# A change to a kernel

A Trainium2 kernel in raw Bass. Each change is traced through the code before it is run; then its result is given, and at the end why.

## The inputs

From the reference program:

~~~python
kernel_name = 'mk_gnn_ffn_d2_gnn_r8_8fb75c'
~~~

The reference program's inputs, by name, type and shape:

~~~text
x: float32 [1250, 512]
src: int32 [20000]
dst: int32 [20000]
edge_weight: float32 [20000]
L0_gnn_eps: float32 []
L0_gnn_W1: float32 [512, 1024]
L0_gnn_b1: float32 [1024]
L0_gnn_g1: float32 [1024]
L0_gnn_be1: float32 [1024]
L0_gnn_W2: float32 [1024, 512]
L0_gnn_b2: float32 [512]
L0_gnn_g2: float32 [512]
L0_gnn_be2: float32 [512]
L0_ffn_gate_w: float32 [1, 512, 8]
L0_ffn_experts: float32 [8, 512, 512]
L1_gnn_weight: float32 [512, 512]
L1_ffn_rw: float32 [7, 512]
L1_ffn_rb: float32 [7]
L1_ffn_w1: float32 [8, 512, 2048]
L1_ffn_b1: float32 [8, 2048]
L1_ffn_w2: float32 [8, 2048, 512]
L1_ffn_b2: float32 [8, 512]
~~~

## The kernel

This version passes the check below. Parts that the changes do not touch are left out, as marked.

~~~python
from contextlib import ExitStack
import numpy as np
import concourse.bass as bass
from concourse import mybir
F32 = mybir.dt.float32
F32R = mybir.dt.float32r
F16 = mybir.dt.float16
BF16 = mybir.dt.bfloat16
I32 = mybir.dt.int32
ACT = mybir.ActivationFunctionType
ALU = mybir.AluOpType
X = mybir.AxisListType.X
N = 1250
D = 512
TR = 125
NT = N // TR
# ... lines 17 to 27 left out
SLOTS = 2
# ... lines 29 to 37 left out
NE = 8
TOP = N // NE
PLACES = 160
NP = NE * PLACES
CH = PLACES // 2
NG = NP // 128
# ... lines 44 to 55 left out
DG_TOP, DG_STEP, DG_FIRST, DG_END = 0, 8, 16, 18
# ... lines 57 to 62 left out
C_SEL = C_W2K + NW
C_Q = C_SEL + 2 * SLOTS
C_G = C_Q + 128
C_TOKEN = C_G + NG
C_END = C_TOKEN + 2 * NT
def shape_constants():
# ... lines 69 to 83 left out
    c[:, C_SEL:C_Q] = (2 * p[:, None, None] + np.arange(2)[:, None] - np.arange(SLOTS)).reshape(128, 2 * SLOTS)
# ... lines 85 to 89 left out
    c[:, C_Q:C_G] = np.arange(128)
    c[:, C_G:C_TOKEN] = np.arange(NG)
    token = TR * np.arange(NT)[None] + p[:, None]
    c[:, C_TOKEN:] = np.stack([token // 128 * 128, token % 128], 2).reshape(128, 2 * NT)
    digits = np.zeros((128, DG_END), np.float32)
    tried = np.zeros((128, len(SHIFTS) + 1), np.float32)
    for r, s in enumerate(SHIFTS):
# ... lines 97 to 99 left out
        digits[:, DG_TOP + r] = np.where(used, TOP, 2 * N)
    for r in range(len(SHIFTS)):
        digits[:, DG_STEP + r] = (0 if r == HIGH - 1 else tried[:, r + 1]) - tried[:, r]
    digits[:, DG_FIRST] = tried[:, 0]
    digits[:, DG_FIRST + 1] = tried[:, HIGH]
    return c, digits
# ... lines 106 to 124 left out
class Steps:
    def __init__(self, semaphore):
        self.engine, self.semaphore, self.n = None, semaphore, 0
    def on(self, engine):
        self.engine = engine
        return self
    def mark(self, ins):
        ins.then_inc(self.semaphore, 1)
        self.n += 1
        return self.n
    def wait(self, n=None):
        self.engine.wait_ge(self.semaphore, self.n if n is None else n)
    def then(self, ins):
        n = self.mark(ins)
        self.wait()
        return n
# ... lines 141 to 145 left out
def phase_adjacency(nc, sem, g):
    RING = 3
    LOAD = 5
    room = Room(nc, g.scratch_at)
# ... lines 150 to 169 left out
    room = Room(nc, CUT_END)
# ... lines 171 to 177 left out
    at = Record()
# ... lines 179 to 208 left out
    later_loads = [
        (g.digits[:, :], g.bits_d), (g.eps0[:, :], g.gnn0_eps.partition_broadcast(128)),
# ... lines 211 to 247 left out
    with nc.Block() as block:
        @block.sync
        def _(sp):
# ... lines 251 to 253 left out
            sp.dma_start(g.edge_consts[:, :], g.consts_d[:, C_COL:C_Q]).then_inc(tables_loaded, 16)
# ... lines 255 to 262 left out
        def _(v):
            s = g.steps.on(v)
# ... lines 265 to 268 left out
            s.then(v.tensor_scalar(win_i[:, :], raw_i[:, 1, :], float(WIN_MUL), 0.0, ALU.mult, ALU.add))
# ... lines 270 to 278 left out
            s.then(v.tensor_scalar(scaled_i[:, :], raw_i[:, 0, :], float(SRC_MUL), float(16 << SRC_SHIFT),
                                   ALU.mult, ALU.add))
            s.then(v.tensor_single_scalar(high_i[:, :], scaled_i[:, :], SRC_SHIFT, ALU.logical_shift_right))
            s.mark(v.scalar_tensor_tensor(out=keylow[:, 1, :], in0=high_i[:, :], scalar=-float(TR),
                                          in1=raw_i[:, 0, :], op0=ALU.mult, op1=ALU.add))
            s.then(v.scalar_tensor_tensor(out=part_key[:, :], in0=win_i[:, :], scalar=float(KEY - WIN),
                                          in1=raw_i[:, 1, :], op0=ALU.mult, op1=ALU.add))
            at.keyed = s.mark(v.scalar_tensor_tensor(out=keylow[:, 0, :], in0=high_i[:, :], scalar=float(WIN),
# ... lines 287 to 290 left out
            s.then(v.tensor_scalar(meets1[:, :], ext[:, 0], g.rowno[0:NW, :], None, ALU.is_le))
# ... lines 292 to 299 left out
            s.then(v.tensor_scalar(lohi[:, 0:1], ends[:, 0:1], 256.0, float(NB - 1), ALU.add, ALU.min))
            at.diag = s.mark(v.tensor_scalar(diag[:, :], g.ident[0:NW, 0:NW], lohi[:, 0:1], None, ALU.mult))
            at.span = s.mark(v.scalar_tensor_tensor(out=span[:, :], in0=lohi[:, 1:2], scalar=-float(SLOTS),
# ... lines 303 to 305 left out
            at.chosen = s.mark(v.tensor_tensor(
                chosen[:, :, :, :].rearrange("q h u w -> q (h u) w"),
                g.psum[0:EQ, 2, 0:NW].unsqueeze(1).to_broadcast(shape),
                g.slot_at[0:EQ, :].unsqueeze(2).to_broadcast(shape), ALU.is_equal))
# ... lines 310 to 316 left out
            m, need = v.alloc_register("more_made_blocks"), v.alloc_register("more_used_needed")
# ... lines 318 to 323 left out
            for n in range(NSETS):
# ... lines 325 to 331 left out
                v.tensor_tensor(L[:, n % RING, 0:pairs], g.lows[0:EB, :].unsqueeze(1).to_broadcast(shape),
                                g.pair_low[:, windows, :].rearrange("p w u -> p (w u)").unsqueeze(2).to_broadcast(shape),
                                ALU.is_equal).then_inc(low_made, 1)
                if n == 0:
                    v.wait_ge(turned, KEY_PICKED)
                    s.then(v.tensor_tensor(g.pair_key[:, :, :].rearrange("p w u -> p u w"),
                                           picked(PICK_KEY).rearrange("p (u w) -> p u w", u=SLOTS),
                                           g.w2k[0:EB, :].unsqueeze(1).to_broadcast([EB, SLOTS, NW]), ALU.subtract))
# ... lines 340 to 342 left out
                v.tensor_tensor(E[:, n % RING, 0:pairs], g.columns[0:EB, :].unsqueeze(1).to_broadcast(shape),
                                g.pair_key[:, windows, :].rearrange("p w u -> p (w u)").unsqueeze(2).to_broadcast(shape),
                                ALU.is_equal).then_inc(column_made, 1)
                v.reg_mov(need, m)
                with v.Fori(0, extra[n % LOAD]) as k:
                    lo = load_first(v, first, n)
                    v.wait_ge(more_used, v.snap(need))
                    for j in range(pairs // SLOTS):
                        b = lo[j] + k
                        v.tensor_scalar(L_more[:, n % 2, j, :], g.lows[0:EB, :],
                                        g.by_block[:, 1, bass.ds(b + SLOTS, 1)], None, ALU.is_equal)
                        ins = v.tensor_scalar(E_more[:, n % 2, j, :], g.columns[0:EB, :],
                                              float(KEY * (n * SET + j + 1)),
                                              g.by_block[:, 0, bass.ds(b + SLOTS, 1)], ALU.add, ALU.is_equal)
                    ins.then_inc(more_made, 1)
                    v.reg_add(m, m, 1)
                    v.reg_add(need, m, 1)
# ... lines 360 to 388 left out
        def _(t):
            t.sem_inc(more_used, 2)
            t.sem_inc(drained, 2 * RING)
            t.wait_ge(g.steps.semaphore, at.spread)
# ... lines 393 to 397 left out
            t.wait_ge(g.steps.semaphore, at.keyed)
# ... lines 399 to 405 left out
            t.wait_ge(g.steps.semaphore, at.diag)
            t.matmul(g.psum[0:EQ, 2, 0:NW], g.ones[0:NW, 0:EQ], diag[:, :],
                     start=True, stop=True).then_inc(turned, 1)
            t.wait_ge(g.steps.semaphore, at.span)
            t.transpose(g.psum[0:1, ROWS, 0:NW], lohi[:, 0:1], g.ident[0:NW, 0:NW])
            t.transpose(g.psum[0:1, ROWS, NW:2 * NW], span[:, :], g.ident[0:NW, 0:NW]).then_inc(turned, 1)
            t.wait_ge(g.steps.semaphore, at.chosen)
# ... lines 413 to 417 left out
            t.wait_ge(g.steps.semaphore, at.blocks)
# ... lines 419 to 421 left out
            for n in range(NSETS):
# ... lines 423 to 429 left out
                if n in TILE_SET:
                    i = TILE_SET[n]
                    if i == 0:
                        t.wait_ge(g.steps.semaphore, at.vecs)
# ... lines 434 to 492 left out
        def _(a):
# ... lines 494 to 501 left out
            a.wait_ge(g.steps.semaphore, at.blocks)
# ... lines 503 to 597 left out
def phase_gnn0(nc, sem, g):
# ... lines 599 to 601 left out
    at = A1_END + A0_BYTES
# ... lines 603 to 608 left out
    room = Room(nc, A1_END + 2 * COLS)
# ... lines 610 to 654 left out
    with nc.Block() as block:
# ... lines 656 to 669 left out
        def _(q):
# ... lines 671 to 674 left out
            q.tensor_tensor(g.gate_part[:, :, :], by_tile, g.rstd[:, :].unsqueeze(2).to_broadcast(shape),
                            ALU.mult).then_inc(gate_step, 1)
            q.tensor_tensor(g.gate_base[:, :, :], g.shift[:, :].unsqueeze(2).to_broadcast(shape),
                            gate_sum.unsqueeze(1).to_broadcast(shape), ALU.mult).then_inc(gate_step, 1)
# ... lines 679 to 810 left out
        def _(v):
            s = g.steps.on(v)
# ... lines 813 to 877 left out
            for i in range(2):
                cut2(i)
            norm1(KH0 - 1)
            for i in range(2, len(order2)):
                cut2(i)
            for b, (lo, hi) in enumerate(BLOCKS):
                for d in range(KD):
                    v.wait_ge(m2_drained, KD * b + d + 1)
                    made = s.mark(v.bn_stats(bn.stats[:, d * 3 + b, :], g.yT[:, d, lo:hi]))
                    if b == 2 and d:
                        s.wait(made - 1 if d == 1 else made - 2)
                        s.mark(v.bn_aggr(bn.mv4[:, d - 1, :], bn.stats[:, 3 * d - 3:3 * d, :]))
            s.wait(made)
            s.then(v.bn_aggr(bn.mv4[:, KD - 1, :], bn.stats[:, 3 * KD - 3:3 * KD, :]))
            bn_scale_shift(v, s, g, m2_var, m2_dev, 1, bn.mv4[:, :, 0], bn.mv4[:, :, 1], g.b2v[:, :], g.g2v[:, :],
                           g.be2v[:, :], bn.scale[:, 0:KD], None,
                           [bn.a[:, 0:KD], bn.b[:, 0:KD], bn.c[:, 0:KD], bn.d[:, 0:KD]])
            v.tensor_tensor(bn.shift[:, 0:KD], bn.b[:, 0:KD], g.be2v[:, :], ALU.add).then_inc(m2_scaled, 1)
def turn_y(g):
    def produce(t, i, out):
        for d in range(KD):
            ins = t.transpose(out[:, d * 128:(d + 1) * 128], g.yT[:, d, i * TR:(i + 1) * TR], g.ident[:, :])
        return ins
    return produce
def project(g):
    def produce(t, i, out):
        c = slice(i * TR, (i + 1) * TR)
        for k in range(KD):
            ins = cut_products(t, out, (g.gthi[:, k, c], g.gtlo[:, k, c]),
                               (g.WThi[:, k, :], g.WTlo[:, k, :]), k == 0, k == KD - 1)
        return ins
    return produce
def turn_groups():
    return [(t, c, min(4, NT - c)) for t in range(NT) for c in range(t, NT, 4)]
TURNS = len(turn_groups())
TURNS_IN_SINKHORN = SINKHORN + 2
assert TURNS == TURNS_IN_SINKHORN + len(SHIFTS)
def turn_bank(i):
    return 2 * (i % 3) if i < TURNS_IN_SINKHORN else 5
def turn_tensor(t, g, turned, moved, i):
    r, c0, n = turn_groups()[i]
    if i >= TURNS_IN_SINKHORN:
        t.wait_ge(moved, 2 * i)
    elif i >= 3:
        t.wait_ge(moved, 2 * (i - 2))
    for j in range(n):
        t.transpose(g.psum[0:TR, turn_bank(i), j * TR:(j + 1) * TR],
                    g.A1T[0:TR, c0 + j, r * TR:(r + 1) * TR], g.ident[0:TR, 0:TR])
        ins = t.transpose(g.psum[0:TR, turn_bank(i) + 1, j * TR:(j + 1) * TR],
                          g.A1T[0:TR, r, (c0 + j) * TR:(c0 + j + 1) * TR], g.ident[0:TR, 0:TR])
    ins.then_inc(turned, 1)
def turn_scalar(a, g, turned, moved, i):
    r, c0, n = turn_groups()[i]
    a.wait_ge(turned, i + 1)
    a.activation(g.A1T[0:TR, r, c0 * TR:(c0 + n) * TR], g.psum[0:TR, turn_bank(i), 0:n * TR],
                 ACT.Copy).then_inc(moved, 1)
    a.wait_ge(moved, 2 * i + 1)
    a.activation(g.A1T[0:TR, c0:c0 + n, r * TR:(r + 1) * TR],
                 g.psum[0:TR, turn_bank(i) + 1, 0:n * TR].rearrange("p (c w) -> p c w", c=n),
                 ACT.Copy).then_inc(moved, 1)
def phase_route(nc, sem, g, produce, rows):
    room = Room(nc, g.route_at)
    gT = g.gT
    P16 = room("plan_sixteen_times", [TR, NT, NE, 16], F32)
    above_c = room("above_candidate", [128, N], F32)
    assert room.next <= g.route_end
    room = Room(nc, g.route_at2)
    gates = room("gates", [TR, NT, NE], F32)
    gate_shift = room("gate_shift", [TR, NT, NE], F32)
    tables = room("place_tables", [128, C_END - C_Q], F32)
    tables16 = room("place_tables_bf16", [128, C_TOKEN - C_Q], BF16)
    hot_place = room("place_onehot", [TR, NT, 128], BF16)
    hot_group = room("group_onehot", [TR, NT, NG], BF16)
    token_part = room("token_by_group", [TR, NT, NG, 2], BF16)
    token = room("token_of_place_f32", [128, NG], F32)
    place_i = room("place_i", [TR, NT], I32)
    digits_i = room("place_digits_i", [TR, 2, NT], I32)
    digits = room("place_digits", [TR, 2, NT], BF16)
    plan = room("plan", [TR, NT, NE], F32)
    rank, chosen = (room(name, [TR, NE, NT], F32) for name in ("rank", "chosen"))
# ... lines 958 to 963 stand in the diff
    rcol = small("rcol", [TR, NE], F32)
    rowsum = small("rowsum", [TR, NT], F32)
    rrow = small("rrow", [TR, NT], F32)
    bits = small("threshold_bits", [128, 1], I32)
    low_bits = small("threshold_low_bits", [128, 1], I32)
    cand = small("candidate_bits", [128, 1], I32)
    count = small("count", [128, 1], F32)
    enough = small("enough", [128, 1], BF16)
    diag = small("threshold_diag", [128, NE], F32)
    need = small("need", [TR, NE], F32)
    place = small("place", [TR, NT], F32)
    is_out = small("is_out", [TR, NT], F32)
    at = Record()
    at.tried = [None] * len(SHIFTS)
    produced = sem("c_produced")
    added = sem("c_added")
    stats = g.norm.next_rows()
    normed = sem("c_normed")
    gated = sem("r_gated")
    copied = sem("r_copied")
    to_sum = sem("r_to_sum")
    moved = sem("r_moved")
    to_count = sem("r_to_count")
    counted = sem("r_counted")
    back = sem("r_back")
    applied = sem("r_applied")
    turned_a = sem("r_turned_a")
# ... lines 991 to 996 stand in the diff
    by_expert = plan[:, :, :].rearrange("p t e -> p e t")
    def flat(ap):
        return ap.rearrange("p e t -> p (e t)")
    def make_bf16(v, s):
        for to, of in ((ident16, g.ident), (ones16, g.ones), (blk16, g.blk16)):
            s.mark(v.tensor_copy(to[:, :], of))
        s.mark(v.tensor_tensor(upto16[:, :], g.upto, g.ones, ALU.subtract))
        at.steps_made = s.mark(v.tensor_copy(step16[:, :], g.digits[:, DG_STEP:DG_END]))
    with nc.Block() as block:
        @block.vector
        def _(v):
            s = g.steps.on(v)
            lo, hi = BLOCKS[0]
            for d in range(KD // 2, KD):
                at.scaled = s.mark(v.tensor_scalar(g.yT[:, d, lo:hi], g.yT[:, d, lo:hi], g.bn.scale[:, d:d + 1],
                                                   g.bn.shift[:, d:d + 1], ALU.mult, ALU.add))
            for d in range(KD // 2, KD):
                s.wait(at.scaled - (KD - 1 - d))
                at.applied = s.mark(v.tensor_scalar(g.yT[:, d, lo:hi], g.yT[:, d, lo:hi], 0.0, None, ALU.max))
            make_bf16(v, s)
            norm = NormSteps(v, s, g, stats)
            for i in range(NT + NormSteps.LAG):
                if i < NT:
                    v.wait_ge(produced, i + 1)
                    v.tensor_tensor(g.x_rows[:, i, :], g.x_rows[:, i, :], g.psum[0:TR, i % 4, :],
                                    ALU.add).then_inc(added, 1)
                    v.wait_ge(added, i + 1)
                else:
                    if i == NT + 1:
                        v.wait_ge(moved, 1)
                        s.mark(v.tensor_tensor(gates[:, :, :], g.gate_base[:, :, :],
                                               g.psum[0:TR, 7, 0:NT * NE].rearrange("p (t e) -> p t e", t=NT), ALU.add))
                norm.step(i)
            def cut_rest(e, i):
                half = slice(i % 2 * 256, (i % 2 + 1) * 256)
                v.wait_ge(w_hi, KD * e + i // 2 + 1)
                v.tensor_tensor((g.ewlo0, g.ewlo1)[e][:, i // 2, half], g.eraw[:, e, i // 2, half],
                                (g.ewhi0, g.ewhi1)[e][:, i // 2, half].bitcast(F32), ALU.subtract).then_inc(w_lo, 1)
            shape = [TR, NT, NE]
            v.wait_ge(stats.ready, stats.after(NT - 1))
            s.wait()
            s.mark(v.tensor_tensor(gates[:, :, :], gates[:, :, :], g.rstd[:, :].unsqueeze(2).to_broadcast(shape),
                                   ALU.mult))
            s.then(v.tensor_tensor(gate_shift[:, :, :], g.shift[:, :].unsqueeze(2).to_broadcast(shape),
                                   g.x_gates[:, NT * NE:(NT + 1) * NE].unsqueeze(1).to_broadcast(shape), ALU.mult))
            s.then(v.tensor_tensor(gates[:, :, :], gates[:, :, :], gate_shift[:, :, :], ALU.add))
            s.then(v.tensor_scalar(plan[:, :, :], gates[:, :, :], FLOOR, None, ALU.max))
            for i in range(SINKHORN):
                v.tensor_reduce(colsum[:, :], by_expert, X, ALU.add).then_inc(to_sum, 1)
                cut_rest(0, i)
                v.wait_ge(moved, i + 2)
                s.then(v.reciprocal(rcol[:, :], g.psum[0:TR, 6, 0:NE]))
                s.then(v.tensor_tensor(plan[:, :, :], plan[:, :, :], rcol[:, :].unsqueeze(1).to_broadcast([TR, NT, NE]),
                                       ALU.mult))
                s.then(v.tensor_reduce(rowsum[:, :], plan[:, :, :], X, ALU.add))
                s.then(v.reciprocal(rrow[:, :], rowsum[:, :]))
                s.then(v.tensor_tensor(plan[:, :, :], plan[:, :, :], rrow[:, :].unsqueeze(2).to_broadcast([TR, NT, NE]),
                                       ALU.mult))
            at.planned = s.mark(v.tensor_copy(P16[:, :, :, :], plan[:, :, :].unsqueeze(3).to_broadcast(
                [TR, NT, NE, 16])))
            v.wait_ge(moved, SINKHORN + 2)
            for r, shift in enumerate(SHIFTS):
                if r:
                    v.wait_ge(counted, r)
                if r < HIGH:
                    at.tried[r] = s.then(v.tensor_copy(cand[:, :], g.psum[:, 7, 16:17]))
                else:
                    if r == HIGH:
                        s.mark(v.tensor_copy(bits[:, :], g.psum[:, 7, 16:17]))
                    at.tried[r] = s.then(v.tensor_copy(low_bits[:, :], g.psum[:, 7, 17:18]))
                    s.then(v.tensor_tensor(cand[:, :], bits[:, :], low_bits[:, :], ALU.bitwise_or))
                s.then(v.tensor_scalar(above_c[:, :].rearrange("p (b c) -> p b c", b=5), V, cand[:, :].bitcast(F32),
                                       0.0, ALU.is_ge, ALU.add, accum_out=count[:, :]))
                v.tensor_scalar(enough[:, :], count[:, :], g.digits[:, DG_TOP + r:DG_TOP + r + 1], float(2**shift),
                                ALU.is_ge, ALU.mult).then_inc(to_count, 1)
                cut_rest(1, r)
            v.wait_ge(counted, len(SHIFTS))
            s.then(v.tensor_copy(low_bits[:, :], g.psum[:, 7, 17:18]))
            s.then(v.tensor_tensor(bits[:, :], bits[:, :], low_bits[:, :], ALU.bitwise_or))
# ... lines 1076 to 1126 stand in the diff
        @block.tensor
        def _(t):
            def gate_part(j):
                b, d = divmod(j, KD)
                lo, hi = BLOCKS[b]
                ins = t.matmul(g.psum[0:NE, 4 + b, 0:hi - lo], g.gate[:, d, :], g.yT[:, d, lo:hi],
                               start=d == 0, stop=d == KD - 1)
                if d == KD - 1:
                    ins.then_inc(gated, 1)
            def gate_turn(b):
                t.wait_ge(copied, b + 1)
                for i in ((0, 1, 2), (3, 4, 5), (6, 7, 8, 9))[b]:
                    ins = t.transpose(g.psum[0:TR, 7, i * NE:(i + 1) * NE], gT[:, i * TR:(i + 1) * TR],
                                      g.ident[0:NE, 0:NE])
                return ins
            for i in range(NT):
                if i == 0:
                    t.wait_ge(g.steps.semaphore, at.applied)
                    t.wait_ge(applied, 2)
                elif i in (3, 6):
                    t.wait_ge(applied, 2 + KD * (i // 3))
                if i >= 4:
                    t.wait_ge(added, i - 3)
                produce(t, i, g.psum[0:TR, i % 4, :]).then_inc(produced, 1)
                if 3 <= i < 9:
                    gate_part(2 * i - 6)
                    gate_part(2 * i - 5)
            gate_turn(0)
            gate_turn(1)
            gate_turn(2).then_inc(moved, 1)
            t.wait_ge(added, NT)
            turn_tensor(t, g, turned_a, moved_a, 0)
            for i in range(SINKHORN):
                t.wait_ge(to_sum, i + 1)
                t.matmul(g.psum[0:TR, 6, 0:NE], g.ones[0:TR, 0:TR], colsum[:, :], start=True,
                         stop=True).then_inc(moved, 1)
                turn_tensor(t, g, turned_a, moved_a, 1 + i)
            turn_tensor(t, g, turned_a, moved_a, 1 + SINKHORN)
            t.wait_ge(g.steps.semaphore, at.steps_made)
            for c in range(2):
                t.matmul(g.psum[:, 7, 16 + c:17 + c], ident16[:, :],
                         step16[:, DG_FIRST - DG_STEP + c:DG_FIRST - DG_STEP + c + 1], start=c == 0, stop=False,
                         skip_group_check=True)
            t.wait_ge(g.steps.semaphore, at.planned)
            t.wait_ge(moved_a, 2 * TURNS_IN_SINKHORN)
            for i in range(NT):
                ins = t.transpose(g.psum[:, i // 2, i % 2 * TR:(i % 2 + 1) * TR],
                                  P16[:, i, :, :].rearrange("p e c -> p (e c)"), g.ident[0:TR, 0:TR])
            ins.then_inc(moved, 1)
            for r in range(len(SHIFTS)):
                column = g.psum[:, 7, 16:17] if r < HIGH else g.psum[:, 7, 17:18]
                t.wait_ge(g.steps.semaphore, at.tried[r])
                t.matmul(column, ident16[:, :], step16[:, r:r + 1], start=False, stop=False, skip_group_check=True)
                turn_tensor(t, g, turned_a, moved_a, TURNS_IN_SINKHORN + r)
                t.wait_ge(to_count, r + 1)
                t.matmul(column, blk16[:, :], enough[:, :], start=False, stop=True,
                         skip_group_check=True).then_inc(counted, 1)
            def over_tokens(bank, weights, of):
                return t.matmul(g.psum[0:TR, bank, 0:NE * NT], weights[0:TR, 0:TR], flat(of[:, :, :]), start=True,
# ... lines 1186 to 1201 stand in the diff
        @block.scalar
        def _(a):
            def apply(b, d):
                lo, hi = BLOCKS[b]
                a.activation(g.yT[:, d, lo:hi], g.yT[:, d, lo:hi], ACT.Relu, bias=g.bn.shift[:, d:d + 1],
                             scale=g.bn.scale[:, d:d + 1]).then_inc(applied, 1)
            def cut_w(e, k):
                a.wait_ge(g.w_loaded[e], 16)
                a.activation((g.ewhi0, g.ewhi1)[e][:, k, :], g.eraw[:, e, k, :], ACT.Copy).then_inc(w_hi, 1)
            for d in range(KD // 2):
                apply(0, d)
            for d in range(KD):
                apply(1, d)
            for i in range(NT + 2):
                j = i - 2
                if i < NT:
                    deviation(a, g, stats, i)
                if i in (1, 2):
                    apply(2, 2 * i - 2)
                    apply(2, 2 * i - 1)
                if 0 <= j < NT:
                    a.wait_ge(stats.ready, stats.after(j))
                    norm_rows(a, g, rows, j).then_inc(normed, 1)
                if i in (3, 5, 7):
                    b = (i - 3) // 2
                    lo, hi = BLOCKS[b]
                    a.wait_ge(gated, b + 1)
                    a.activation(gT[:, lo:hi], g.psum[0:NE, 4 + b, 0:hi - lo], ACT.Copy).then_inc(copied, 1)
            for i in range(TURNS):
                turn_scalar(a, g, turned_a, moved_a, i)
                if i < 2 * KD:
                    cut_w(i // KD, i % KD)
        @block.gpsimd
# ... lines 1235 to 1240 stand in the diff
                sp.dma_start(g.eraw[:, e], g.experts[e].rearrange("(k p) d -> p k d", p=128)).then_inc(
                    g.w_loaded[e], 16)
            sp.dma_start(tables[:, :], g.consts_d[:, C_Q:C_END]).then_inc(tables_in, 16)
            for t in range(NT):
                sp.wait_ge(normed, t + 1)
                sp.dma_start(g.c_d[t * TR:(t + 1) * TR, :], g.c_rows[:, t, :]).then_inc(g.c_stored, 16)
            for e in range(2):
                sp.wait_ge(w_lo, len(SHIFTS) * (e + 1))
                sp.dma_start(g.eraw[:, e], g.experts[e + 2].rearrange("(k p) d -> p k d", p=128)).then_inc(
                    g.w_loaded[e], 16)
class Gather1:
    RING = 3
    EARLY = 3
    def __init__(self, sem, g):
        self.g = g
        self.hi_cut = sem("g1_hi")
        self.lo_cut = sem("g1_lo")
        self.used = sem("g1_used")
        self.summed = sem("g1_summed")
        self.t_hi = sem("g1_thi")
        self.t_lo = sem("g1_tlo")
        both = [(b, k) for k in range(NT - 2) for b in range(2)]
        self.order = both + [(b, k) for b in range(2) for k in (NT - 2, NT - 1)] + [(2, k) for k in range(NT)]
    def chunks_behind(self, k):
        return range(2 * k + 1, 2 * k + 3) if k >= 1 else ()
    def scalar_chunk(self, a, i):
        g, (b, k) = self.g, self.order[i]
        lo, hi = BLOCKS[b]
        if i >= self.RING:
            a.wait_ge(self.used, i - self.RING + 1)
        a.activation(g.a1hi[:, i % self.RING, 0:hi - lo], g.A1T[0:TR, k, lo:hi], ACT.Copy).then_inc(self.hi_cut, 1)
    def scalar_drain(self, a, b):
        g, (lo, hi) = self.g, BLOCKS[b]
        a.wait_ge(self.summed, b + 1)
        for d in range(KD):
            a.activation(g.gthi[:, d, lo:hi], g.psum[:, b % 2 * 4 + d, 0:hi - lo], ACT.Copy).then_inc(self.t_hi, 1)
    def scalar_rest(self, a):
        self.scalar_drain(a, 0)
        for i in range(2 * NT + 1, 3 * NT):
            if i == 2 * NT + 2:
                self.scalar_drain(a, 1)
            self.scalar_chunk(a, i)
    def vector_chunk(self, v, i):
        g, (b, k) = self.g, self.order[i]
        lo, hi = BLOCKS[b]
        v.wait_ge(self.hi_cut, i + 1)
        v.tensor_tensor(g.a1lo[:, i % self.RING, 0:hi - lo], g.A1T[0:TR, k, lo:hi],
                        g.a1hi[:, i % self.RING, 0:hi - lo].bitcast(F32), ALU.subtract).then_inc(self.lo_cut, 1)
    def vector_drain(self, v, b):
        g, (lo, hi) = self.g, BLOCKS[b]
        for d in range(KD):
            v.wait_ge(self.t_hi, b * KD + d + 1)
            v.tensor_tensor(g.gtlo[:, d, lo:hi], g.psum[:, b % 2 * 4 + d, 0:hi - lo],
                            g.gthi[:, d, lo:hi].bitcast(F32), ALU.subtract).then_inc(self.t_lo, 1)
    def vector_rest(self, v):
        self.vector_drain(v, 0)
        for i in range(2 * NT + 1, 3 * NT):
            if i == 2 * NT + 2:
                self.vector_drain(v, 1)
            self.vector_chunk(v, i)
    def tensor(self, t, rows_hi, rows_lo):
        g = self.g
        for i, (b, k) in enumerate(self.order):
            lo, hi = BLOCKS[b]
            moving = (g.a1hi[:, i % self.RING, 0:hi - lo], g.a1lo[:, i % self.RING, 0:hi - lo])
            def out(d):
                return g.psum[:, b % 2 * 4 + d, 0:hi - lo]
            def rows(part, d):
                return part[:, k, d * 128:(d + 1) * 128]
            if b == 2 and k == 0:
                t.wait_ge(self.t_lo, KD)
            t.wait_ge(self.lo_cut, i + 1)
            if i == 0:
                t.wait_ge(rows_hi, 1)
                for d in range(KD):
                    t.matmul(out(d), rows(g.r1hi, d), moving[0], start=True, stop=False)
                    t.matmul(out(d), rows(g.r1hi, d), moving[1], start=False, stop=False)
                t.wait_ge(rows_lo, 1)
                for d in range(KD):
                    ins = t.matmul(out(d), rows(g.r1lo, d), moving[0], start=False, stop=False)
# ... lines 1321 to 1329 left out
def phase_experts(nc, sem, g):
# ... lines 1331 to 1342 left out
    back = [sem(f"x_back{i}") for i in range(NG // 2 + 1)]
# ... lines 1344 to 1357 left out
    with nc.Block() as block:
        @block.gpsimd
        def _(q):
            q.wait_ge(g.c_stored, 16 * NT)
            for i in range(NG):
                q.indirect_dma_start(g.g_rows[:, i, :], None, g.c_d[:, :],
                                     bass.IndirectOffsetOnAxis(ap=g.token_of[:, i:i + 1], axis=0),
                                     bounds_check=N - 1, oob_is_err=False).then_inc(back[arrival(i)], 16)
            for i in range(4):
                q.wait_ge(stored[i], 16 * 4)
            q.wait_ge(x_lo, NG)
            for t in range(NT):
                q.indirect_dma_start(g.fetched_rows[:, t, :], None, g.results_d[:, :],
                                     bass.IndirectOffsetOnAxis(ap=g.place_from[:, t:t + 1], axis=0),
                                     bounds_check=NP - 1, oob_is_err=False).then_inc(fetched[fetch_of[t]], 16)
        @block.sync
        def _(sp):
            for c in range(2 * NE):
# ... lines 1376 to 1380 left out
                if c == NG:
                    sp.wait_ge(x_lo, NG)
# ... lines 1383 to 1386 left out
        def _(a):
# ... lines 1388 to 1397 left out
            for e in range(NE):
                if 1 <= e < NE - 1:
                    cut_w(e + 1)
                for h in range(2):
# ... lines 1402 to 1406 left out
                    if c + 2 < NG:
# ... lines 1408 to 1431 left out
        def _(v):
# ... lines 1433 to 1437 left out
            s = g.steps.on(v)
# ... lines 1439 to 1445 left out
            for e in range(NE):
                if 1 <= e < NE - 1:
                    cut_w(e + 1)
                for i in (2 * e + 2, 2 * e + 3):
                    if i < NG:
# ... lines 1451 to 1485 left out
        def _(t):
            def turn_x(i):
                t.wait_ge(back[arrival(i)], 16 if i < 2 else 32)
# ... lines 1489 to 1496 left out
            for e in range(NE):
# ... lines 1498 to 1500 left out
                for h in range(2):
# ... lines 1502 to 1511 left out
                    if c + 2 < NG:
# ... lines 1513 to 1525 left out
FORMS = 20
WFORMS = 18
def tree_buffers(nc, g, low, middle, high):
    room = Room(nc, low)
# ... lines 1530 to 1535 left out
    room.next = max(room.next, over.next)
# ... lines 1537 to 1545 left out
        at = room.next
        lo = room(f"w1_forms_lo{n}", [128, WFORMS, 128], F32R)
        return hi, lo, Room(nc, at)(f"w1_forms{n}", [128, WFORMS, 128], F32)
    room = Room(nc, middle)
# ... lines 1550 to 1557 left out
    room = Room(nc, high)
# ... lines 1559 to 1572 left out
def phase_tree(nc, sem, g, produce, rows):
# ... lines 1574 to 1607 left out
    active = sem("t_active")
# ... lines 1609 to 1668 left out
        for lo, hi in ((0, EVEN_ROWS), (EVEN_ROWS, TR)):
# ... lines 1670 to 1681 left out
    def form_high(i, j):
        half = FORMS // 2
        return g.xhi_first[:, i:j, :] if i < half else g.xhi_late[:, i - half:j - half, :]
    with nc.Block() as block:
# ... lines 1686 to 1721 left out
        def _(q):
# ... lines 1723 to 1758 left out
            q.tensor_tensor(g.pairs[:, :, :].rearrange("p t (n b) -> p t n b", n=2),
                            g.branch[:, :, :, 0:1].to_broadcast([TR, NT, 2, 2]), by_node[:, :, 1:3, :],
                            ALU.mult).then_inc(leaf_step, 1)
            q.wait_ge(leaf_step, 1)
            q.tensor_tensor(g.leaf[:, :, :].rearrange("p t (n b) -> p t n b", n=4),
                            g.pairs[:, :, :].unsqueeze(3).to_broadcast([TR, NT, 4, 2]), by_node[:, :, 3:7, :],
# ... lines 1765 to 1768 left out
        def _(a):
# ... lines 1770 to 1822 left out
            def gelu(G, which, b, j):
                to = slot_of(hid, G, b, j)
                a.wait_ge(mixed, summed(G, which))
                a.activation(to, to, ACT.Gelu, bias=bias(G, j)).then_inc(active, 1)
            def gelu_10(G):
                a.wait_ge(product, made(G, "A6"))
                wait_block_free(a, G, 2)
                a.activation(slot_of(hid, G, 2, 1), g.psum[:, B1, 0:width(2)], ACT.Gelu,
                             bias=bias(G, 1)).then_inc(active, 1)
            def high(G, b, j):
                a.wait_ge(active, activated(G, b, j))
# ... lines 1834 to 1840 left out
            def gelu_plain(b, j):
                a.wait_ge(opened, 2 * b + j + 1)
                a.activation(slot_of(hid, 0, b, j), g.psum[:, PLAIN_BANK[b][j], 0:width(b)], ACT.Gelu,
                             bias=bias(0, j)).then_inc(active, 1)
# ... lines 1845 to 1910 left out
        def _(t):
# ... lines 1912 to 1955 left out
            def first_layer(G):
# ... lines 1957 to 1963 left out
                if G == 1:
                    t.wait_ge(active, activated(0, 2, 0))
# ... lines 1966 to 1968 left out
                if G == 1:
                    t.wait_ge(active, activated(0, 2, 1))
# ... lines 1971 to 1973 left out
                if G > 1:
                    t.wait_ge(active, activated(G - 1, 2, 1))
# ... lines 1976 to 2041 left out
            t.wait_ge(active, activated(0, 0, 0))
# ... lines 2043 to 2045 left out
            t.wait_ge(active, activated(0, 0, 1))
# ... lines 2047 to 2062 left out
        def _(v):
# ... lines 2064 to 2172 left out
            s = g.steps.on(v)
# ... lines 2174 to 2314 left out
def gnn_ffn_kernel(nc, x, src, dst, edge_weight, gnn0_eps, gnn0_W1, gnn0_b1, gnn0_g1, gnn0_be1, gnn0_W2,
                   gnn0_b2, gnn0_g2, gnn0_be2, gate_w, experts, gnn1_weight, rw, rb, w1, b1, w2, b2,
                   consts_d, bits_d, out):
    with ExitStack() as ctx:
        def sem(name):
            return ctx.enter_context(nc.semaphore(name))
# ... lines 2321 to 2327 left out
        g.psum = ctx.enter_context(nc.psum_tensor("psum", [128, 8, 512], F32))
        g.x_loaded, g.W2_loaded = sem("x_loaded"), sem("W2_loaded")
        g.steps = Steps(sem("vector_steps"))
# ... lines 2331 to 2339 left out
        g.place0 = g.small[:, C_PLACE:C_PLACE + NE]
# ... lines 2341 to 2343 left out
        g.digits = keep("digits", [128, DG_END], F32)
# ... lines 2345 to 2359 left out
        g.token_of = keep("token_of_place", [128, NG], I32)
        g.place_from = keep("place_from", [TR, NT], I32)
# ... lines 2362 to 2381 left out
        room = Room(nc, REG)
        g.A1T = room("A1T", [128, NT, ND], F32)
        g.A0T = room("A0T", [128, NT, ND], BF16)
        g.edge_consts = room("edge_consts", [128, C_Q - C_COL], F32)
# ... lines 2386 to 2389 left out
        g.slot_at = g.edge_consts[:, C_SEL - C_COL:C_Q - C_COL]
# ... lines 2391 to 2399 left out
        room = Room(nc, CUT_END)
        g.thi = room("hT_hi", [128, KD, N], F32R)
        g.tlo = room("hT_lo", [128, KD, N], F32R)
        room = Room(nc, room.next + 32 + 2 * BW * 4 + 16)
# ... lines 2404 to 2410 left out
        room = Room(nc, A1_END)
# ... lines 2412 to 2418 left out
        room = Room(nc, g.y_at + COLS)
        g.gT = room("gates_T", [NE, N], F32)
        room = Room(nc, places_at)
        g.g_rows = room("rows_by_place", [128, NG, D], F32)
# ... lines 2423 to 2435 left out
        room = Room(nc, A1_END)
# ... lines 2437 to 2479 left out
~~~

## The check

Each version is built for the chip and then run in the instruction-level simulator with its race detector on. The run must end, and the outputs must be finite and agree with the reference within bounds. A version can fail by a data race, a semaphore race, a deadlock, NaN or inf, wrong values, a read of memory that it has not written, or a refusal by the build. The simulator fills memory that was never written with NaN and refuses most reads of bytes that still belong to an earlier tile.

## Change 1, to the kernel above

~~~diff
--- before.py
+++ after.py
@@ -958,6 +958,7 @@
     above, equal, active = (room(name, [TR, NE, NT], BF16) for name in ("above", "equal", "active"))
     ident16, ones16, upto16, blk16 = (room(name, [128, 128], BF16) for name in (
         "identity_bf16", "ones_bf16", "upto_bf16", "groups_bf16"))
+    place16 = room("first_places_bf16", [TR, NE, NT], BF16)
     step16 = room("digit_steps_bf16", [128, DG_END - DG_STEP], BF16)
     small = Room(nc, g.route_small)
     colsum = small("colsum", [TR, NE], F32)
@@ -991,6 +992,7 @@
     moved_a = sem("r_moved_a")
     tables_in = sem("r_tables_in")
     tables_cut = sem("r_tables_cut")
+    parted = sem("r_parted")
     w_hi = sem("r_w_hi")
     w_lo = sem("r_w_lo")
     V = g.psum[:, 0:5, 0:2 * TR]
@@ -1076,51 +1078,50 @@
             at.threshold = s.mark(v.tensor_scalar(diag[:, :], g.first16[:, :], bits[:, :].bitcast(F32), None, ALU.mult))
             v.wait_ge(back, 1)
             least = g.psum[0:TR, 7, 0:NE].unsqueeze(2).to_broadcast([TR, NE, NT])
-            s.mark(v.tensor_tensor(above[:, :, :], by_expert, least, ALU.is_gt))
+            at.above = s.mark(v.tensor_tensor(above[:, :, :], by_expert, least, ALU.is_gt))
             at.compared = s.mark(v.tensor_tensor(equal[:, :, :], by_expert, least, ALU.is_equal))
             v.wait_ge(back, 2)
-            s.mark(v.tensor_reduce(need[:, :], g.psum[0:TR, 7, 0:NE * NT].rearrange("p (e t) -> p e t", e=NE),
+            s.mark(v.tensor_reduce(need[:, :], g.psum[0:TR, 4, 0:NE * NT].rearrange("p (e t) -> p e t", e=NE),
                                    X, ALU.add))
             def running():
                 s.then(v.tensor_tensor_scan(flat(rank[:, :, :]), g.not_first_tile[0:TR, :],
                                             g.psum[0:TR, 6, 0:NE * NT], 0.0, ALU.mult, ALU.add))
-                s.then(v.tensor_tensor(flat(rank[:, :, :]), flat(rank[:, :, :]), g.psum[0:TR, 5, 0:NE * NT],
-                                       ALU.add))
-            running()
-            s.then(v.tensor_scalar(need[:, :], need[:, :], -1.0, float(TOP), ALU.mult, ALU.add))
+                return s.then(v.tensor_tensor(flat(rank[:, :, :]), flat(rank[:, :, :]),
+                                              g.psum[0:TR, 5, 0:NE * NT], ALU.add))
+            v.wait_ge(back, 3)
+            at.ranked = running()
             s.then(v.tensor_tensor(rank[:, :, :], rank[:, :, :], need[:, :].unsqueeze(2).to_broadcast([TR, NE, NT]),
-                                   ALU.is_le))
-            s.then(v.tensor_tensor(rank[:, :, :], rank[:, :, :], equal[:, :, :], ALU.mult))
+                                   ALU.add))
+            s.then(v.scalar_tensor_tensor(out=rank[:, :, :], in0=rank[:, :, :], scalar=float(TOP),
+                                          in1=equal[:, :, :], op0=ALU.is_le, op1=ALU.mult))
             s.then(v.tensor_tensor(chosen[:, :, :], above[:, :, :], rank[:, :, :], ALU.add))
             at.active = s.mark(v.scalar_tensor_tensor(out=active[:, :, :], in0=by_expert, scalar=0.5,
                                                       in1=chosen[:, :, :], op0=ALU.is_gt, op1=ALU.mult))
             s.then(v.tensor_reduce(is_out[:, :], chosen[:, :, :].rearrange("p e t -> p t e"), X, ALU.add))
             s.then(v.tensor_scalar(is_out[:, :], is_out[:, :], 1.0, None, ALU.add))
             s.then(v.reciprocal(is_out[:, :], is_out[:, :]))
-            v.wait_ge(back, 3)
+            v.wait_ge(back, 4)
             running()
-            s.then(v.tensor_tensor(rank[:, :, :], rank[:, :, :],
-                                   g.place0[0:TR, :].unsqueeze(2).to_broadcast([TR, NE, NT]), ALU.add))
             s.then(v.tensor_tensor(rank[:, :, :], rank[:, :, :], active[:, :, :], ALU.mult))
             s.then(v.tensor_reduce(place[:, :], rank[:, :, :].rearrange("p e t -> p t e"), X, ALU.max))
-            s.mark(v.tensor_scalar(g.place_from[:, :], place[:, :], -1.0, 0.0, ALU.add, ALU.max))
             s.then(v.tensor_scalar(place_i[:, :], place[:, :], -1.0, None, ALU.add))
             s.mark(v.tensor_single_scalar(digits_i[:, 0, :], place_i[:, :], 127, ALU.bitwise_and))
             s.then(v.tensor_single_scalar(digits_i[:, 1, :], place_i[:, :], 7, ALU.logical_shift_right))
             s.then(v.tensor_copy(digits[:, :, :], digits_i[:, :, :]))
             v.wait_ge(tables_cut, 1)
-            s.then(v.tensor_tensor(hot_group[:, :, :], digits[:, 1, :].unsqueeze(2).to_broadcast([TR, NT, NG]),
-                                   tables16[0:TR, C_G - C_Q:C_TOKEN - C_Q].unsqueeze(1).to_broadcast([TR, NT, NG]),
-                                   ALU.is_equal))
-            numbers = tables[0:TR, C_TOKEN - C_Q:].rearrange("p (t a) -> p t a", a=2)
-            s.mark(v.tensor_tensor(token_part[:, :, :, :], hot_group[:, :, :].unsqueeze(3).to_broadcast([TR, NT, NG, 2]),
-                                   numbers.unsqueeze(2).to_broadcast([TR, NT, NG, 2]), ALU.mult))
-            at.hot = s.mark(v.tensor_tensor(hot_place[:, :, :], digits[:, 0, :].unsqueeze(2).to_broadcast([TR, NT, 128]),
-                                            tables16[0:TR, 0:128].unsqueeze(1).to_broadcast([TR, NT, 128]),
-                                            ALU.is_equal))
+            at.grouped = s.mark(v.tensor_tensor(
+                hot_group[:, :, :], digits[:, 1, :].unsqueeze(2).to_broadcast([TR, NT, NG]),
+                tables16[0:TR, C_G - C_Q:C_TOKEN - C_Q].unsqueeze(1).to_broadcast([TR, NT, NG]), ALU.is_equal))
+            at.hot = []
+            for lo in (0, NT // 2):
+                half = [TR, NT // 2, 128]
+                at.hot.append(s.mark(v.tensor_tensor(
+                    hot_place[:, lo:lo + NT // 2, :], digits[:, 0, lo:lo + NT // 2].unsqueeze(2).to_broadcast(half),
+                    tables16[0:TR, 0:128].unsqueeze(1).to_broadcast(half), ALU.is_equal)))
+            s.mark(v.tensor_scalar(g.place_from[:, :], place[:, :], -1.0, 0.0, ALU.add, ALU.max))
             s.mark(v.scalar_tensor_tensor(out=g.share[:, :], in0=place[:, :], scalar=1.0, in1=is_out[:, :],
                                           op0=ALU.min, op1=ALU.mult))
-            v.wait_ge(back, 4)
+            v.wait_ge(back, 5)
             s.then(v.tensor_reduce(token[:, :], g.psum[:, 0, 0:2 * NG].rearrange("p (g a) -> p g a", a=2),
                                    X, ALU.add))
             s.mark(v.tensor_copy(g.token_of[:, :], token[:, :]))
@@ -1186,16 +1187,23 @@
                                 stop=True)
             t.wait_ge(g.steps.semaphore, at.threshold)
             t.matmul(g.psum[0:TR, 7, 0:NE], g.ones[:, 0:TR], diag[:, :], start=True, stop=True).then_inc(back, 1)
+            t.wait_ge(moved_a, 2 * TURNS)
+            t.wait_ge(g.steps.semaphore, at.above)
+            over_tokens(4, ones16, above).then_inc(back, 1)
             t.wait_ge(g.steps.semaphore, at.compared)
-            t.wait_ge(moved_a, 2 * TURNS)
-            over_tokens(7, ones16, above)
             over_tokens(6, ones16, equal)
             over_tokens(5, upto16, equal).then_inc(back, 1)
+            t.wait_ge(tables_cut, 2)
+            t.wait_ge(g.steps.semaphore, at.ranked)
+            t.matmul(g.psum[0:TR, 5, 0:NE * NT], ident16[0:TR, 0:TR], flat(place16[:, :, :]), start=True, stop=False)
             t.wait_ge(g.steps.semaphore, at.active)
             over_tokens(6, ones16, active)
-            over_tokens(5, upto16, active).then_inc(back, 1)
-            t.wait_ge(g.steps.semaphore, at.hot)
+            t.matmul(g.psum[0:TR, 5, 0:NE * NT], upto16[0:TR, 0:TR], flat(active[:, :, :]), start=False,
+                     stop=True).then_inc(back, 1)
+            t.wait_ge(parted, 1)
             for i in range(NT):
+                if i in (0, NT // 2):
+                    t.wait_ge(g.steps.semaphore, at.hot[i // (NT // 2)])
                 ins = t.matmul(g.psum[:, 0, 0:2 * NG], hot_place[:, i, :],
                                token_part[:, i, :, :].rearrange("p g a -> p (g a)"), start=i == 0, stop=i == NT - 1)
             ins.then_inc(back, 1)
@@ -1235,6 +1243,13 @@
         def _(q):
             q.wait_ge(tables_in, 16)
             q.tensor_copy(tables16[:, :], tables[:, 0:C_TOKEN - C_Q]).then_inc(tables_cut, 1)
+            q.tensor_copy(place16[:, :, :], g.place0[0:TR, :].unsqueeze(2).to_broadcast([TR, NE, NT])).then_inc(
+                tables_cut, 1)
+            q.wait_ge(tables_cut, 2)
+            numbers = tables[0:TR, C_TOKEN - C_Q:].rearrange("p (t a) -> p t a", a=2)
+            q.wait_ge(g.steps.semaphore, at.grouped)
+            q.tensor_tensor(token_part[:, :, :, :], hot_group[:, :, :].unsqueeze(3).to_broadcast([TR, NT, NG, 2]),
+                            numbers.unsqueeze(2).to_broadcast([TR, NT, NG, 2]), ALU.mult).then_inc(parted, 1)
         @block.sync
         def _(sp):
             for e in range(2):
~~~

### Trace

1. The diff, hunk by hunk.
 - Adds `place16`, bf16 `[TR, NE, NT]`, between `blk16` and `step16`.
 - Adds semaphore `parted`.
 - Vector: names `at.above`; reads `need` from bank 4 instead of 7; adds `v.wait_ge(back, 3)`; `running()` returns a count; the comparison becomes `(rank + need) <= TOP`, times `equal`; the addition of `place0` goes; later waits become `back` 4 and 5; `token_part` leaves Vector; `hot_place` is made in two halves; `place_from` moves later.
 - Tensor: the above sum goes to bank 4 with its own increment; `place16` is put into bank 5 ahead of the active sum; waits on `tables_cut` 2, `at.ranked`, `parted` and `at.hot[0..1]`.
 - GpSimd: makes `place16` and `token_part`.

2. Space. `place16` takes 8·10·2 = 160 bytes per partition, and only `step16` (20 bytes) shifts behind it. `small` starts at `g.route_small`. The bound of the `route_at2` region is in omitted lines, so no total can be formed. The printed lines show no overlap.

3. `back` count. Tensor increments: threshold matmul 1, bank 4 sum 2, upto/equal 3, upto/active 4, last place matmul 5. Vector waits 1, 2, 3, 4, 5, each before the read of that product. All increments come from Tensor, whose matmuls complete in program order. The numbering agrees.

4. Can bank 4 still be in use when `over_tokens(4, ones16, above)` starts? `V = g.psum[:, 0:5, 0:2 * TR]` reads bank 4 in each threshold trip through `s.then`. The last such read precedes the mark `at.above`, and Tensor waits for `at.above`. While Vector runs the `equal` comparison it reads bank 7, and Tensor writes bank 4, so banks differ. The PSUM rule of the Trainium skill (two engines must not touch one bank × quadrant together) is kept. After `back` 2 Vector reduces bank 4 while Tensor writes 6 and 5. No later write to bank 4 stands in this phase.

5. Banks 5 and 6, first use. `turn_bank` is 5 for the late turns, and `turn_scalar` drains 5 and 6. `t.wait_ge(moved_a, 2 * TURNS)` now comes earlier, still before both sums. Scalar's loop reaches 2·TURNS without needing `back`. Vector's first `running()` reads 6 then 5 after `back` 3.

6. Banks 5 and 6, second use. The `place16` matmul writes bank 5 after `at.ranked`. That count is returned by `s.then(...)` on the add that reads bank 5; the scan of bank 6 finished before it. `over_tokens(6, ones16, active)` waits for `at.active`, later still. Does the bank 6 group with start=True disturb the open group in bank 5? The skill says `first_mm` clears the bits of its own bank only, so bank 5 keeps its bits and the upto/active matmul (`start=False`) adds to place0. Both matmuls there have the same 125 partitions and 80 columns. The sum is correct.

7. Values of the choice. Formerly rank ≤ 156 − count(above); now rank + count ≤ 156, all small integers in fp32. `need` is marked without a wait, then the scan's `s.then` waits for a higher count, so `need` is complete before the add. The `scalar_tensor_tensor` writes `rank` in place over the same elements with bf16 `equal` as in1, the same shape of instruction as the one for `active`. `equal` was marked before `back` 3 could be reached. This is equivalent.

8. Values of the place. Old: scan + bank 5 + place0. New: bank 5 holds place0 + (upto − ones) sum; bank 6 alone goes through the scan, so place0 is not accumulated over tiles. Is place0 exact in bf16? The line setting `C_PLACE` is omitted. The passing code takes place − 1 with ranks starting at 1, into NE·PLACES = 1280 places; this fits e·160 = 5e·32, at most 1120 = 35·32, six significant bits, exact in bf16. Inactive entries are still multiplied by zero.

9. `place16` producer. GpSimd copies `g.place0[0:TR, :]` broadcast to `[125, 8, 10]`, SBUF to SBUF, and Tensor waits for `tables_cut` 2. `ident16` is made by `make_bf16` ahead of many Vector marks Tensor has already waited for. `g.small` was read in this phase by Vector without a local wait; GpSimd's first read here rests on the order between phases, whose lines are not all printed. `phase_gnn0` similarly lets GpSimd read constants at the start of a block.

10. `tables_cut`. Both increments come from GpSimd, in order: tables16, then place16. Vector's wait for 1 covers tables16; moreover `back` 4 already implies `tables_cut` 2. The Pool warning of the skill concerns reading partitions another core wrote; these copies and the product stay on their own partitions, and `q.wait_ge(tables_cut, 2)` stands between anyway.

11. `token_part`. GpSimd waits for `at.grouped`, the mark on `hot_group`, and `tables` was awaited by `tables_in` 16. Operands are SBUF only: bf16 `[125,10,10,2]`, fp32 `numbers` of the same shape, bf16 output, three free dims as on Vector before. The values 0..1152 in steps of 128, and 0..127, are exact in bf16. Tensor waits for `parted` 1 before the first read. The Vector block is traced first, so `at.grouped` exists.

12. Place loop, NT = 10. i = 0 waits `at.hot[0]` (tiles 0–4), i = 4 has no new wait and reads tile 4, i = 5 waits `at.hot[1]` (tiles 5–9), i = 9 stops and increments `back` to 5. The halves read `digits`, completed by `s.then`. Bank 0 was last read by the threshold passes. Moving `place_from` behind them is harmless: `place` is complete and not rewritten.

13. Cycle check. Vector at `back` 4 needs Tensor, which needs `at.active` and GpSimd's `tables_cut` 2. GpSimd needs only the table DMA there. Then GpSimd needs `at.grouped`, issued after `tables_cut` 1; Tensor needs `parted`; Vector at `back` 5 has already issued both halves. No cycle arises.

14. Weighing. The riskiest new access is the early overwrite of bank 5 by the `place16` matmul, closed by `t.wait_ge(g.steps.semaphore, at.ranked)`. What remains is the 160 bytes in an unprinted region and the hidden value of place0; neither shows a fault. The forecast is a pass.

Verdict before the run: it passes the check (chance of passing: 87 in 100).

### Result

The version passed the check. It also gave the right result on a Trainium2 chip.

## Why change 1 passed

A near version failed with a data race:

~~~text
PsumBankConflict: PSUM bank conflict (core 0): PE WRITE(psum) and the earlier DVE READ(psum) both use PSUM bank 7, partitions 0-31, and nothing orders them: the earlier instruction is DVE instruction #684 and engine PE is only synchronized with DVE instructions through #683.
Prior Instruction I-7746 : DVE TensorTensor out=[dt.bfloat16@equal_7408_set:[[80, 125], [1, 80]]] in=[dt.float32@plan_7404_set:[[80, 125], [1, 8], [8, 10]], dt.float32@psum_set+3584:[[4096, 125], [1, 8], [0, 10]]] op=AluOpType.is_equal  update:S[vector_steps]++1
[cut]
~~~

From that version to this one:

~~~diff
--- before.py
+++ after.py
@@ -1082,5 +1082,5 @@
             at.compared = s.mark(v.tensor_tensor(equal[:, :, :], by_expert, least, ALU.is_equal))
             v.wait_ge(back, 2)
-            s.mark(v.tensor_reduce(need[:, :], g.psum[0:TR, 7, 0:NE * NT].rearrange("p (e t) -> p e t", e=NE),
+            s.mark(v.tensor_reduce(need[:, :], g.psum[0:TR, 4, 0:NE * NT].rearrange("p (e t) -> p e t", e=NE),
                                    X, ALU.add))
             def running():
@@ -1190,5 +1190,5 @@
             t.wait_ge(moved_a, 2 * TURNS)
             t.wait_ge(g.steps.semaphore, at.above)
-            over_tokens(7, ones16, above).then_inc(back, 1)
+            over_tokens(4, ones16, above).then_inc(back, 1)
             t.wait_ge(g.steps.semaphore, at.compared)
             over_tokens(6, ones16, equal)
~~~

The easiest place to break is the early above sum. Tensor now starts it after `t.wait_ge(g.steps.semaphore, at.above)`, while the Vector comparison marked `at.compared` may still read `g.psum[0:TR, 7, 0:NE]` through `least`.

What keeps it right is `over_tokens(4, ones16, above).then_inc(back, 1)`, with `need` reduced from the same bank 4. That bank's last earlier reads are the threshold passes over `V`. They end in `s.then`, before `at.above`.

The near version had `over_tokens(7, ones16, above).then_inc(back, 1)`. Its message names a DVE read by `TensorTensor` with `op=AluOpType.is_equal` at `psum_set+3584`; 3584 / 512 is bank 7. PE was synchronized only through #683, and the equality is #684. #683 is likely the `is_gt` comparison.

Both the message and the Trainium skill's PSUM page give the rule: accesses by two engines to one bank and quadrant must be ordered, reads against writes included. Before the change, the wait for `at.compared` stood ahead of the sum into bank 7 and protected it.

The trace in hindsight. The forecast was right. Step 4 decided it: it sets Vector's `equal` read of bank 7 against Tensor's write of bank 4.

Step 14 is false in "The riskiest new access is the early overwrite of bank 5": the near version broke on the above sum, closed by bank 4.

Step 9 is false in "`phase_gnn0` similarly lets GpSimd read constants at the start of a block": the printed reads include `g.rstd` and `g.shift`, per-row statistics, after left-out lines.

Step 2 rested on omitted region bounds, step 8 on a guess at `C_PLACE`, and step 9 on unprinted phase ordering. The pass settles the space, and shows the place values and the read of `g.place0` sound for the check; the chip run also gave the right result.

To carry over. When a PSUM write is moved ahead to wait on an earlier Vector mark, list every Vector read of that bank issued after the mark that does not itself wait for the write; either those reads are ordered ahead of the write, as the wait for `at.compared` did, or the write needs a bank or quadrant they do not touch.
